# A change to a kernel

A Trainium2 kernel in raw Bass. Each change is traced through the code before it is run; then its result is given, and at the end why.

## The inputs

From the reference program:

~~~python
kernel_name = 'mk_lm_tower_d2_tok_ids512_r4_30dbb5'
~~~

The reference program's inputs, by name, type and shape:

~~~text
x: int32 [8, 500]
fside_BS_value: float32 [8, 500]
L0_tok_emb_table: float32 [15000, 128]
L0_tok_w_val: float32 [500, 128]
L0_tok_b_val: float32 [500, 128]
L0_tok_gamma_g: float32 [128]
L0_tok_beta_g: float32 [128]
L0_tok_gamma_v: float32 [128]
L0_tok_beta_v: float32 [128]
L0_attn_ln_gamma: float32 [128]
L0_attn_ln_beta: float32 [128]
L0_attn_Win: float32 [128, 128]
L0_attn_bin_: float32 [128]
L0_attn_Wout: float32 [128, 128]
L0_attn_bout: float32 [128]
L0_attn_Lambda_re: float32 [32, 64]
L0_attn_Lambda_im: float32 [32, 64]
L0_attn_Bmat: float32 [32, 64]
L0_attn_C_re: float32 [32, 64]
L0_attn_C_im: float32 [32, 64]
L0_attn_Dvec: float32 [32]
L0_ffn_Wr: float32 [128, 8]
L0_ffn_br: float32 [8]
L0_ffn_W1: float32 [8, 128, 512]
L0_ffn_b1: float32 [8, 512]
L0_ffn_W2: float32 [8, 512, 128]
L0_ffn_b2: float32 [8, 128]
L1_attn_Wq: float32 [128, 128]
L1_attn_bq: float32 [128]
L1_attn_Wk: float32 [128, 128]
L1_attn_bk: float32 [128]
L1_attn_Wv: float32 [128, 128]
L1_attn_bv: float32 [128]
L1_attn_Wo: float32 [128, 128]
L1_attn_bo: float32 [128]
L1_attn_samp_idx: int32 [2560]
L1_ffn_g1: float32 [128, 8]
L1_ffn_g2: float32 [8, 128, 8]
L1_ffn_W1: float32 [8, 8, 128, 256]
L1_ffn_b1: float32 [8, 8, 256]
L1_ffn_W2: float32 [8, 8, 256, 128]
L1_ffn_b2: float32 [8, 8, 128]
~~~

## The kernel

This version passes the check below. Parts that the changes do not touch are left out, as marked.

~~~python
from contextlib import ExitStack
import math
import concourse.bass as bass
from concourse import mybir
F32 = mybir.dt.float32
BF16 = mybir.dt.bfloat16
F16 = mybir.dt.float16
# ... lines 8 to 13 stand in the diff
D = 128
B, L = 8, 500
R = 125
J = L // R
NT = B * J
NC, NS, CS = 32, 64, 4
KA, KB = 16, 32
KROW = 1024
GM = L + (J - 1) * R
GROUPS = [(j, lo, hi) for j in range(J) for lo, hi in ((0, 3), (3, 6), (6, 8))]
# ... lines 24 to 27 left out
SPLIT = 5
class Ffn:
    def __init__(self, n, groups, experts, picks, hidden, wide, w1, b1, w2, b2):
        self.n, self.G, self.E, self.K = n, groups, groups * experts, picks
        self.HC = hidden // 128
        self.wide = wide
        self.names = w1, b1, w2, b2
        self.parts = [J * SPLIT, J * (B - SPLIT)] if n else [NT]
        self.part_blocks = [-(-t * R * picks // 128) for t in self.parts]
        self.blocks = sum(self.part_blocks)
        self.tiles = self.blocks + len(self.parts) * (self.E - 1)
        self.VE = len(self.parts) * self.E
        self.tab = self.tiles + 4 if n else self.tiles + 10
        self.turn_at = {self.turn_tile(n): n for n in range(2, self.blocks)}
        self.banks = self.E * NT // 512 or 1
        self.wcols = hidden + self.HC
        self.w1_at = 0 if n else W0_AT
        self.w2_at = self.w1_at + self.E * self.wcols
# ... lines 46 to 54 left out
U, RING = 4, 8
W0_AT = 24576
FFN = [Ffn(0, 1, 8, 2, 512, 8, "L0_ffn_W1", "L0_ffn_b1", "L0_ffn_W2", "L0_ffn_b2"),
       Ffn(1, 8, 8, 4, 256, 72, "L1_ffn_W1", "L1_ffn_b1", "L1_ffn_W2", "L1_ffn_b2")]
W2_EARLY = 16
A_AT = FFN[1].w2_at + W2_EARLY * 256
BIGC = FFN[1].w2_at + FFN[1].E * 256
TAB = FFN[1].tab
FIRST_TILES = FFN[1].part_blocks[0] + FFN[1].E - 1
# ... lines 64 to 68 left out
KEEP = {0: 32, 1: 67}
def ap(t, offset, dims):
    return bass.AP(tensor=t, offset=offset, ap=[list(d) for d in dims])
class Steps:
    def __init__(self, eng, sem):
        self.eng, self.sem, self.n = eng, sem, 0
    def did(self, instruction):
        self.n += 1
        instruction.then_inc(self.sem, 1)
        return self.n
    def then(self, instruction):
        self.did(instruction)
        self.settle()
    def settle(self):
        self.eng.wait_ge(self.sem, self.n)
def bank_plan():
# ... lines 85 to 95 left out
    for f in (0, 1):
# ... lines 97 to 99 left out
        plan += [(f"count{f}", 0, "dve")] + [(f"rank{f}", i, "dve") for i in range(FFN[f].banks)]
# ... lines 101 to 105 left out
        plan += [(f"holder{f}", i, "dve") for i in range(len(FFN[f].parts))] + pairs * f
# ... lines 107 to 114 left out
def tower_kernel(nc, a, out):
# ... lines 116 to 127 left out
    with ExitStack() as ctx:
# ... lines 129 to 133 left out
        def sb(name, shape, dt=F32):
            return ctx.enter_context(nc.sbuf_tensor(name, shape, dt))
        xrows = nc.dram_tensor("xrows", (R * NT, D), F32)
        results = [nc.dram_tensor(f"results{n}", (tiles * 128, D), F32)
                   for n, tiles in enumerate((FFN[0].tiles, FIRST_TILES, FFN[1].tiles - FIRST_TILES))]
# ... lines 139 to 142 left out
        big = sb("big", [128, BIGC])
        h = sb("h", [R, NT, D])
        wide = sb("wide", [128, 3 * NT * D])
# ... lines 146 to 151 left out
        cst = sb("cst", [128, 640])
        ident = cst[:, 0:128]
# ... lines 154 to 158 left out
        ids32 = early[0:NT, 0:R].bitcast(I32)
        ids32f = early[0:NT, 128:128 + R]
        val32 = early[0:NT, 256:256 + R]
        idsT = cst[:, 296:296 + NT].bitcast(I32)
        valT = cst[0:R, 264:264 + NT]
# ... lines 164 to 166 left out
        lnc = sb("lnc", [128, 4])
        rowv = aside[0:1, 9 * D:12 * D].rearrange("p (q d) -> p q d", q=3)
        ones = sb("ones", [128, 128])
        bnst = sb("bnst", [R, 2 * J, 6])
        mv = sb("mv", [R, NT, 2])
        rs = sb("rs", [R, NT])
        rs2 = sb("rs2", [R, NT])
        shift = sb("shift", [R, NT])
        bias3b = sb("bias3b", [3, 2 * D + 8], BF16)
        ssm5 = early[0:NC, 384:384 + 10 * NS].rearrange("c (q r n) -> c q r n", q=5, r=2)
        dskip = cst[0:KA, 232:232 + NC]
        sp5 = early[:, 1024:1024 + 5 * NC].rearrange("p (q c) -> p q c", q=5)
        cc = early[:, 1184:1184 + 2 * NC].rearrange("p (q c) -> p q c", q=2)
        alpha = sb("alpha", [128, 5])
        itI = cst[:, 136:136 + KA + KB].bitcast(I32)
        itF = cst[:, 184:184 + KA + KB]
# ... lines 183 to 195 left out
        ltri = sb("ltri", [128, 128], BF16)
        onesb = sb("onesb", [128, 128], BF16)
        tileno = sb("tileno", [128, TAB], F16)
        tileno_i = xbuf[:, 0:TAB].bitcast(I32)
        tokno = sb("tokno", [R, NT])
        holder = sb("holder", [128, HOLD], I32)
        ecolI = sb("ecolI", [128, 1], I32)
        ecol = sb("ecol", [128, 1])
        em8I = sb("em8I", [R, 8], I32)
        em8 = sb("em8", [R, 8])
# ... lines 206 to 216 stand in the diff
        begins0 = sb("begins", [R, 8])
        sofar0 = sb("sofar", [R, 8], BF16)
        ncol = sb("ncol", [128, 1])
        bbt = aside[0:R, 6 * D:7 * D]
        y = gw
        ys = xbuf[:, 0:8 * 512].rearrange("p (g t) -> p g t", g=8)
        wg = aside[:, 5 * D:6 * D]
        got = [zbuf[:, 2760 + D * n:2760 + D * n + D] for n in range(8)]
        def mask_views(f):
            c = FFN[f]
# ... lines 227 to 254 left out
        cT = cst[0:64, 128:128 + L]
        begins = [begins0[:, :], mask_views(1)["rest"][:, 0:128]]
        sofar = [sofar0[:, :], mask_views(1)["rest"][:, 128:192].bitcast(BF16)]
        over_at = W0_AT + 4 * FFN[1].E * NT // 2 + 256 + 512
        overs = [mask_views(0)["pick"][0:8, 0:FFN[0].tab // 2].bitcast(BF16), big[:, over_at:over_at + TAB // 2].bitcast(BF16)]
# ... lines 260 to 267 left out
        def slot_masks(f, g, part, engine):
            if f == 0:
                return {"dve": (0,), "pool": (1,), "act": (2, 3)}[engine]
# ... lines 271 to 273 left out
            return late[engine]
        def columns(c, part):
            if c.n == 0:
                return 0, HOLD
            first = sum(c.part_blocks[:part])
            return first, first + c.part_blocks[part]
        tail = big[:, A_AT:W0_AT]
        tail_at = 0
        def take(n, rows_=128):
# ... lines 283 to 285 left out
            assert tail_at <= W0_AT - A_AT
            return t
        uz = take(512)
        wqT, wkT, wvT, woT = (take(128) for _ in range(4))
# ... lines 290 to 303 left out
        batch_row, chosen = take(1, 64), take(1, 64).bitcast(I32)
# ... lines 305 to 322 left out
        PHASES = ((0, 6), (6, B))
# ... lines 324 to 332 left out
        class Ring:
            def __init__(self, c):
                o = 128 * KEEP[1] if c.n else NT * D
                def take(n, w):
                    nonlocal o
                    r = [wide[:, o + w * i:o + w * i + w] for i in range(n)]
                    o += n * w
                    assert o <= 3 * NT * D
                    return r
                self.blocks = wide[:, 0:128 * KEEP[c.n]]
                self.w1 = take(U, c.wcols)
                o = max(o, 2 * NT * D)
                self.rows, self.hid = take(RING, 128), take(2, 128 * c.HC)
                self.res = take(RING, 128)
                self.res2 = [wide[:, o - 256 * n:o - 256 * n + 256].rearrange("p (o d) -> p o d", o=2) for n in range(RING // 2, 0, -1)]
        block = ctx.enter_context(nc.Block())
# ... lines 349 to 355 left out
        def load_weights(eng, c):
            w1, b1, w2, _ = c.names
            g = "g e" if c.n else "e"
            src = a[w1].rearrange("g e d h -> (g e) d h") if c.n else a[w1]
            src2 = a[w2].rearrange("g e h d -> (g e) h d") if c.n else a[w2]
            w1v = big[:, c.w1_at:c.w1_at + c.E * c.wcols].rearrange("p (e w) -> p e w", e=c.E)
            w2v = big[:, c.w2_at:c.w2_at + c.E * c.HC * D].rearrange("p (e k d) -> p e k d", e=c.E, k=c.HC)
            hid = 128 * c.HC
            step = 8 if c.n else 4
            early = W2_EARLY if c.n else c.E
            for e in range(0, c.E, step):
                eng.dma_start(w1v[:, e:e + step, 0:hid], src[e:e + step].rearrange("e d h -> d e h")).then_inc(S(f"w{c.n}_ld"), 16)
                if e < early:
                    for i in range(e, e + step):
# ... lines 370 to 393 stand in the diff
        def earlier_rows(c, u):
            return 16 * len(range(u % RING, FFN[0].blocks, RING)) if c.n else 0
        def stored(c, tiles, u):
            return 16 * (len(range(u, tiles, RING)) + 1)
        def pick_of(n):
            b, i = n // 16, n % 16
            return i // J, J * b + i % J
        def store_rows(sp, c):
            sp.wait_ge(S(f"x{c.n + 1}_act"), B if c.n else B // 2)
# ... lines 403 to 406 left out
        def expert_dma(sp, c):
            p = f"f{c.n}_"
            if c.n:
                w2v = big[:, c.w2_at:c.w2_at + c.E * c.HC * D].rearrange("p (e k d) -> p e k d", e=c.E, k=c.HC)
                src2 = a[c.names[2]].rearrange("g e h d -> (g e) h d")
                sp.wait_ge(S("emptied_dve"), nth[at["outa", 1]])
                for i in range(W2_EARLY, c.E):
                    if i == (W0_AT - c.w2_at) // 256:
                        sp.wait_ge(S("f1_placed"), 1)
                    sp.dma_start(w2v[:, i], src2[i].rearrange("(k h) d -> h k d", k=c.HC)).then_inc(S("w1_late"), 16)
            ring = Ring(c)
# ... lines 418 to 421 left out
            def tiles(first_tile, count):
                for u in range(1, count, 2):
                    sp.wait_ge(S(p + "res_ready"), first_tile + (u + 3))
                    sp.dma_start(pair(first_tile // 2 + u // 2),
                                 ring.res2[u // 2]).then_inc(S(p + f"res_st{u - 1}"), 16)
            for i in range(c.tiles // RING):
                tiles(i * RING, RING)
            rest = c.tiles % RING
            tiles(c.tiles - rest, rest)
            for u in range(0, RING, 2):
                sp.wait_ge(S(p + f"res_st{u}"), 16 * (c.tiles // RING + (u < rest) + 1))
            sp.wait_ge(S(p + "w1_ready"), c.tiles + 5)
            sp.wait_ge(S(p + "hid_dve"), c.tiles + 3)
            sp.wait_ge(S(p + "hid_act"), c.tiles + 3)
            sp.sem_inc(S(p + "results_in"), 1)
        def expert_vector(dve, c, combine_pick):
            p, ring, v = f"f{c.n}_", Ring(c), nc.vector
            w1v = big[:, c.w1_at:c.w1_at + c.E * c.wcols]
            half = c.HC // 2
            hid = 128 * c.HC
            def stage(w1, u):
                v.tensor_copy(ring.w1[u % U], w1v[:, bass.ds(w1, c.wcols)]).then_inc(S(p + "w1_ready"), 1)
            def turn(n):
                kept = 128 * (n % KEEP[c.n])
                v.tensor_copy(ring.blocks[:, kept:kept + 128], ps[:, n % 2, 0:128]).then_inc(S(p + "blocks_in"), 1)
            def rectify(u):
                w = ring.w1[u % U]
                for k in range(half, c.HC):
                    last = v.tensor_scalar(ring.hid[u % 2][:, 128 * k:128 * k + 128], ps[:, 4 + u % 2, 128 * k:128 * k + 128],
                                           w[:, hid + k:hid + k + 1], 0.0, ALU.add, ALU.max)
                last.then_inc(S(p + "hid_dve"), 1)
# ... lines 453 to 471 stand in the diff
                        dve.wait_ge(S(p + "turned"), n + 1)
# ... lines 473 to 481 stand in the diff
            for i in range(0, c.tiles, RING):
                tiles(i, min(RING, c.tiles - i))
            words.free()
        def expert_scalar(act, c):
            p, ring, s = f"f{c.n}_", Ring(c), nc.scalar
            half, hid = c.HC // 2, 128 * c.HC
            def rectify(u):
                w = ring.w1[u % U]
                for k in range(half):
                    last = s.activation(ring.hid[u % 2][:, 128 * k:128 * k + 128], ps[:, 2 + u % 2, 128 * k:128 * k + 128],
# ... lines 492 to 495 left out
            for u in range(0, RING, 2):
# ... lines 497 to 500 left out
            def tiles(first_tile, count):
                for u in range(count):
                    act.wait_ge(S(p + "hid_filled"), first_tile + (u + 4))
                    rectify(u + 1)
                    act.wait_ge(S(p + "res_filled"), first_tile + (u + 3))
                    if u % 2 == 0:
                        act.wait_ge(S(p + f"res_st{u}"), first_tile * (16 // RING) + 16)
                    s.copy(ring.res[u], ps[:, 6 + u % 2, 0:D]).then_inc(S(p + "res_ready"), 1)
            for i in range(c.tiles // RING):
                tiles(i * RING, RING)
            tiles(c.tiles // RING * RING, c.tiles % RING)
        def expert_tensor(pe, c):
            p, ring, t = f"f{c.n}_", Ring(c), nc.tensor
            w2v = big[:, c.w2_at:c.w2_at + c.E * c.HC * D]
            def turn(u):
                t.transpose(ps[:, u % 2, 0:128], ring.rows[u % RING], ident).then_inc(S(p + "turned"), 1)
            def first(u, kept):
                turned = ring.blocks[:, bass.ds(kept, 128)]
                for k in range(c.HC):
                    last = t.matmul(ps[:, (2 if k < c.HC // 2 else 4) + u % 2, 128 * k:128 * k + 128], ring.w1[u % U][:, 128 * k:128 * k + 128],
                                    turned, start=True, stop=True)
                last.then_inc(S(p + "hid_filled"), 1)
            def second(w2, u):
                w = w2v[:, bass.ds(w2, c.HC * D)]
                for k in range(c.HC):
# ... lines 526 to 532 stand in the diff
            turn(0)
            pe.wait_ge(S("row_ld1"), 16 + earlier_rows(c, 1))
            turn(1)
            pe.wait_ge(S(p + "w1_ready"), 3)
            pe.wait_ge(S(p + "blocks_in"), 1)
            first(0, 0)
# ... lines 539 to 544 stand in the diff
                        pe.wait_ge(S(f"row_ld{n % RING}"), 16 * (n // RING) + 16 + earlier_rows(c, n))
                        pe.wait_ge(S(p + "blocks_in"), n - 1)
                        turn(n)
# ... lines 548 to 559 stand in the diff
        def attention_dma(sp):
            sp.wait_ge(S("emptied_dve"), nth[at["cntrow", 0]])
            every = stack[6 * DK:SROWS].rearrange("p w o h t -> p w (o h t)")
            sp.dma_start(every[:, 0, :].rearrange("p (n t) -> p n t", t=R),
                         onesb[0:1, 0:R].unsqueeze(1).broadcast_to([1, 2 * H * J, R])).then_inc(S("mask_in"), 16)
            sp.dma_start(every[:, 1, :].rearrange("p (n t) -> p n t", t=L),
                         maskrow.unsqueeze(1).broadcast_to([1, 2 * H, L])).then_inc(S("mask_in"), 16)
            def store_part(b, n, ready):
                sp.wait_ge(S(ready), b + 1)
                sp.dma_start(ap(parts_d, (b * 6 + n) * D * L, [[L, D], [3 * D * L, 2], [1, L]]),
# ... lines 570 to 589 left out
        @block.sync
        def _(sp):
            def load(dst, src, sem):
                sp.dma_start(dst, src).then_inc(S(sem), 16)
            load(ids32[:, :], a["x"].rearrange("b (j p) -> (b j) p", p=R), "ld_ids")
            load(val32[:, :], a["fside_BS_value"].rearrange("b (j p) -> (b j) p", p=R), "ld_ids")
            load(wv, a["L0_tok_w_val"].rearrange("(j p) d -> p j d", p=R), "ld_wv")
            load(bv, a["L0_tok_b_val"].rearrange("(j p) d -> p j d", p=R), "ld_wv")
            for q, n in enumerate(["Lambda_re", "Lambda_im", "C_re", "C_im", "Bmat"]):
                for r in range(2):
                    load(ssm5[:, q, r, :], a["L0_attn_" + n], "ld_ssm")
            sp.wait_ge(S("dskip_zero"), 1)
            load(dskip[KA - 1:KA, :], a["L0_attn_Dvec"].rearrange("(o n) -> o n", o=1), "ld_ssm")
            for q, n in enumerate(["gamma_g", "beta_g", "gamma_v", "beta_v"]):
                load(rows[:, q, :], a["L0_tok_" + n].partition_broadcast(R), "ld_val")
            load(wsm[:, 0, :], a["L0_attn_Win"], "ld_w")
            load(wsm[:, 1, :], a["L0_attn_Wout"], "ld_w")
            load(lnc[:, 0:1], a["L0_attn_ln_gamma"].rearrange("(d o) -> d o", o=1), "ld_w")
            load(lnc[:, 1:2], a["L0_attn_ln_beta"].rearrange("(d o) -> d o", o=1), "ld_w")
            load(rowv[:, 0, :], a["L0_attn_bin_"].rearrange("(o d) -> o d", o=1), "ld_w")
            load(bias3[:, 0:D], a["L0_attn_bout"].partition_broadcast(3), "ld_bias")
            load(bias3[:, D:2 * D], a["L1_attn_bo"].partition_broadcast(3), "ld_bias")
            load(bias3[:, 2 * D:], a["L0_ffn_br"].partition_broadcast(3), "ld_bias")
            load(wr[:, 0, 0:8], a["L0_ffn_Wr"], "ld_router")
            load(wr[:, 1, 0:8], a["L1_ffn_g1"], "ld_router")
            load(wr[:, 1, 8:72].rearrange("p (g e) -> p g e", g=8), a["L1_ffn_g2"].rearrange("g d e -> d g e"), "ld_router")
            load(b1r[0:32, 0, :], a["L0_ffn_b1"].rearrange("e (k h) -> (e k) h", k=4), "ld_router")
            load(b1r[:, 1, :], a["L1_ffn_b1"].rearrange("g e (k h) -> (g e k) h", k=2), "ld_router")
            load(b2[0:8, 0, :], a["L0_ffn_b2"], "ld_router")
            load(b2[:, 1, :], a["L1_ffn_b2"].rearrange("g e d -> (g e) d"), "ld_router")
# ... lines 620 to 629 left out
            load_weights(sp, FFN[0])
            for w, n in enumerate("qkvo"):
                load(wraw[:, w, :], a["L1_attn_W" + n].rearrange("(h d) i -> d h i", h=H) if w < 2 else a["L1_attn_W" + n], "ld_attn")
                load(arow[:, w, :], a["L1_attn_b" + n].rearrange("(o d) -> o d", o=1), "ld_attn")
            load(sidx.bitcast(I32), a["L1_attn_samp_idx"].rearrange("(p s) -> p s", p=128), "ld_attn")
            load_weights(sp, FFN[1])
            for f in (0, 1):
                store_rows(sp, FFN[f])
                expert_dma(sp, FFN[f])
                if f == 0:
                    attention_dma(sp)
            for b in range(B):
                sp.wait_ge(S("f1_combined"), FFN[1].K * J * (b + 1))
# ... lines 643 to 645 left out
        @block.gpsimd
        def _(pool):
# ... lines 648 to 658 left out
            for col, top, bot in ((0, math.pi / 2, 0.0), (1, 0.0, -math.pi / 2), (2, math.pi / 2, math.pi)):
                me.then(gp.memset(alpha[0:64, col:col + 1], top))
# ... lines 661 to 667 left out
            me.did(gp.iota(tokno[:, :].bitcast(I32), pattern=[[1, NT]], base=-MIDROW, channel_multiplier=NT))
            me.did(gp.iota(tileno_i, pattern=[[1, TAB]], base=0, channel_multiplier=0))
            me.did(gp.iota(ecolI[:, :], pattern=[[0, 1]], base=0, channel_multiplier=1))
            me.settle()
            me.then(gp.iota(ecolI[64:128, :], pattern=[[0, 1]], base=64 - 1 + FFN[1].part_blocks[0], channel_multiplier=1))
            gp.iota(em8I[:, :], pattern=[[1, 8]], base=-8, channel_multiplier=0).then_inc(S("iota2_ready"), 1)
            pool.wait_ge(S("ids_ready"), 1)
            for t in range(NT):
                gp.indirect_dma_start(tbuf[:, D * t:D * t + D], None, a["L0_tok_emb_table"],
                                      bass.IndirectOffsetOnAxis(ap=idsT[:, t:t + 1], axis=0)
# ... lines 678 to 691 left out
            me.did(gp.iota(i500.bitcast(I32), pattern=[[1, L]], base=0, channel_multiplier=0))
            me.did(gp.iota(batch_row.bitcast(I32), pattern=[[0, 1]], base=0, channel_multiplier=1))
            me.then(gp.memset(own16, 1.0))
            me.then(gp.affine_select(out=own16, in_=own16, compare_op=ALU.is_ge, fill=0.0, base=0,
                                     pattern=[[-DK, H]], channel_multiplier=1))
            gp.affine_select(out=own16, in_=own16, compare_op=ALU.is_ge, fill=0.0, base=DK - 1,
                             pattern=[[DK, H]], channel_multiplier=-1).then_inc(S("aconst_ready"), 1)
            for f in (0, 1):
                c = FFN[f]
                q = f"f{f}_"
# ... lines 702 to 718 left out
                ring = Ring(c)
                for j in range(c.blocks):
                    if j == c.part_blocks[0]:
                        wait_evac(pool, f"holder{f}", 1)
                    if j >= RING:
                        pool.wait_ge(S(q + "turned"), j - RING + 1)
                    gp.indirect_dma_start(ring.rows[j % RING], None, xrows[:, :],
                                          bass.IndirectOffsetOnAxis(ap=holder[:, j:j + 1], axis=0)
                                          ).then_inc(S(f"row_ld{j % RING}"), 16)
                def take_pick(n):
# ... lines 729 to 731 left out
                    gp.indirect_dma_start(ring.rows[n % 8], None, results[1 if n < FIRST_PICKS else 2][:, :],
                                          bass.IndirectOffsetOnAxis(ap=place[f][:, k, t:t + 1], axis=0)
                                          ).then_inc(S(f"got{n % 8}"), 16)
                if f:
                    pool.wait_ge(S(q + "turned"), c.blocks)
                    for u in range(0, RING, 2):
# ... lines 738 to 741 left out
                def first_rest(b):
                    pool.wait_ge(S("part1_ready"), b + 1)
                    gp.tensor_tensor(out=qk_rest, in0=qk_rest, in1=parts[:, :, 0, :], op=ALU.subtract).then_inc(S("rest_ready"), 1)
                def second_rest(b):
                    pool.wait_ge(S("part2_ready"), b + 1)
                    pool.wait_ge(S("rest_ready"), b + 1)
                    gp.tensor_tensor(out=parts[:, :, 2, :], in0=qk_rest, in1=parts[:, :, 1, :], op=ALU.subtract).then_inc(S("parts_ready"), 1)
                def gather(n):
# ... lines 750 to 755 left out
                    gp.indirect_dma_start(got[n % 8], None, results[f][:, :],
                                          bass.IndirectOffsetOnAxis(ap=place[f][:, k, t:t + 1], axis=0)
# ... lines 758 to 765 left out
                if f == 0:
# ... lines 767 to 787 left out
                    for ph in range(2):
                        n = phase(ph)[1]
                        pool.wait_ge(S("chosen_ready"), ph + 1)
                        gp.indirect_dma_start(picked[0:n, :], None, xattn[:, :], bass.IndirectOffsetOnAxis(ap=chosen[0:n, :], axis=0)
# ... lines 792 to 795 left out
        @block.vector
        def _(dve):
# ... lines 798 to 817 left out
            def logits(f, b):
                c, m = FFN[f], mask_views(f)
# ... lines 820 to 830 left out
            def route(c, me, dve):
                f, m = c.n, mask_views(c.n)
                TT, TS = v.tensor_tensor, v.tensor_scalar
                q = f"f{f}_"
# ... lines 835 to 843 left out
                def top(src, hot, n, best, index):
# ... lines 845 to 860 left out
                if f == 0:
                    me.did(v.tensor_copy(m["rest"][:, 0:256], m["lg"]))
                    top(lg, oh[0], 1, small(0, 1), small(2, 1))
                    without(lg, oh[0], flat)
                    top(lg, oh[1], 1, small(1, 1), small(2, 1))
                    r = m["rest"][:, 0:256].rearrange("p (i e t) -> p i e t", i=1, e=8)
                    me.did(TT(out=r, in0=r, in1=over_e(small(0, 1), 1), op=ALU.subtract))
                    TT(out=small(1, 1), in0=small(1, 1), in1=small(0, 1), op=ALU.subtract).then_inc(S("soft_in"), 1)
# ... lines 869 to 879 left out
                else:
                    le = m["le"].rearrange("p (g e t) -> p g e t", g=8, e=8)
                    tmp = m["tmp"].rearrange("p (g e t) -> p g e t", g=8, e=8)
                    top(lg, oh[0], 1, small(0, 1), small(12, 1))
                    without(lg, oh[0], flat)
                    top(lg, oh[1], 1, small(1, 1), small(13, 1))
# ... lines 886 to 891 left out
                    top(rest, eh[0], 2, small(4, 2), small(14, 2))
                    without(rest, eh[0], flat)
                    top(rest, eh[1], 2, small(6, 2), small(16, 2))
                    me.did(TT(out=small(10, 2), in0=small(6, 2), in1=small(4, 2), op=ALU.subtract))
                    TT(out=small(1, 1), in0=small(1, 1), in1=small(0, 1), op=ALU.subtract).then_inc(S("soft_in"), 1)
                    dve.wait_ge(S("soft_out"), 2)
                    me.did(TS(small(0, 1), small(1, 1), 1.0, None, ALU.add))
                    me.then(TS(small(4, 2), small(10, 2), 1.0, None, ALU.add))
# ... lines 900 to 937 left out
                TT(out=m["before"], in0=m["upto"], in1=m["members"], op=ALU.subtract).then_inc(S(q + "counted"), 1)
                wait_bank(dve, f"count{f}")
                pc = bank(at[f"count{f}", 0])
                last_block = ncol[0:c.VE, :]
                me.did(TS(last_block, pc[0:c.VE, 128:129], 127.0, 1.0 / 128.0, ALU.add, ALU.mult))
                if f:
                    me.did(v.tensor_copy(begin[:, 1:c.E], pc[0:R, 0:c.E - 1]))
                    emptied(TS(begin[:, c.E + 1:c.VE], pc[0:R, c.E:c.VE - 1], 128.0 * c.part_blocks[0], None, ALU.add))
                else:
                    emptied(v.scalar_tensor_tensor(begin[:, 1:c.E], tileno[0:R, 1:c.E], float(SPAN), pc[0:R, 0:c.E - 1], ALU.mult, ALU.add))
                me.settle()
                me.then(TS(last_block, last_block, 127.0 / 256.0, MAGIC, ALU.subtract, ALU.add))
                me.then(TS(last_block, last_block, MAGIC, 1.0, ALU.subtract, ALU.max))
                TS(overs[f], tileno[0:c.VE, 0:c.tab], ecol[0:c.VE, :], last_block, ALU.subtract, ALU.is_ge).then_inc(S(q + "counted"), 1)
                dve.wait_ge(S("emptied_dve"), nth[at[f"count{f}", 0]])
                ne = c.E // c.banks
                for i in range(c.banks):
# ... lines 955 to 958 left out
                    for n, part in enumerate(c.parts):
                        at_ = c.E * n + ne * i
                        last = TT(out=slots[:, w].rearrange("p (e t) -> p e t", t=NT)[:, :, lo:lo + part],
                                  in0=bank(at[f"rank{f}", i])[0:R, 0:ne * NT].rearrange("p (e t) -> p e t", t=NT)[:, :, lo:lo + part],
                                  in1=begin[:, at_:at_ + ne].unsqueeze(2).broadcast_to([R, ne, part]), op=ALU.add)
                        lo += part
                        if lo < NT:
                            me.did(last)
                    emptied(last)
                wait_bank(dve, f"expert{f}")
                tab = c.tab
                one, block, wrap, second = (m["tmp"][0:1, tab * n:tab * n + tab] if f else
# ... lines 971 to 993 stand in the diff
                        me.then(TT(out=m["tmp"], in0=flat(oh[k]), in1=S_, op=ALU.mult))
                        me.then(v.tensor_reduce(out=sm[:, k, :], in_=m["tmp"].rearrange("p (e t) -> p t e", t=NT), axis=AX.X, op=ALU.add))
                else:
                    s4 = S_.bitcast(I16)[:, 0:2048].rearrange("p (g e t) -> p g e t", g=8, e=8)
                    w16, rest16 = m["tmp"].bitcast(I16)[:, 0:2048], m["rest"].bitcast(I16)[:, 0:512]
                    for i in range(2):
                        hot_g = hotb[:, 256 * i:256 * i + 256].rearrange("p (g t) -> p g t", g=8).unsqueeze(2).broadcast_to([R, 8, 8, NT])
                        me.then(TT(out=w16.rearrange("p (g e t) -> p g e t", g=8, e=8), in0=s4, in1=hot_g, op=ALU.mult))
                        me.then(TT(out=w16[:, 0:1024], in0=w16[:, 0:1024], in1=w16[:, 1024:2048], op=ALU.add))
# ... lines 1003 to 1010 left out
                of, within = sm[:, 4:4 + c.K, :], sm[:, 8:8 + c.K, :]
                if f:
                    experts = of.rearrange("p (i j) t -> p j i t", i=2)
                    groups_first = sm[:, 8:10, :]
                    lo = J * SPLIT
                    me.did(TS(groups_first[:, :, 0:lo], sm[:, 12:14, 0:lo], 8.0, 72.0, ALU.mult, ALU.add))
                    me.then(TS(groups_first[:, :, lo:], sm[:, 12:14, lo:], 8.0, 72.0 + c.E - 1 - FIRST_TILES, ALU.mult, ALU.add))
                    for j in range(2):
                        me.did(TT(out=experts[:, j], in0=groups_first, in1=sm[:, 14 + 2 * j:16 + 2 * j, :], op=ALU.add))
                    me.settle()
                else:
                    me.then(TS(of, sm[:, 0:c.K, :], (SPAN - 1) / 2.0, 1.0 / SPAN, ALU.subtract, ALU.mult))
                    me.then(TS(of, of, MAGIC, None, ALU.add))
                    me.then(TS(of, of, MAGIC, None, ALU.subtract))
                    me.then(v.scalar_tensor_tensor(sm[:, 0:c.K, :], of, -float(SPAN), sm[:, 0:c.K, :], ALU.mult, ALU.add))
                me.then(v.scalar_tensor_tensor(place[f][0:R, 0:c.K, :], of, 128.0, sm[:, 0:c.K, :], ALU.mult, ALU.add))
                me.then(TS(of, sm[:, 0:c.K, :], 63.5, 1.0 / 128.0, ALU.subtract, ALU.mult))
                me.then(TS(of, of, MAGIC, None, ALU.add))
                me.then(TS(of, of, MAGIC, None, ALU.subtract))
                v.scalar_tensor_tensor(within, of, -128.0, sm[:, 0:c.K, :], ALU.mult, ALU.add).then_inc(S(q + "placed"), 1)
                hot_slot, hot_tile, _ = hot_views(f)
                dve.wait_ge(S(q + "placed"), 1)
                def take_holder(part):
                    lo, hi = columns(c, part)
                    wait_bank(dve, f"holder{f}", part)
                    emptied(TS(holder[:, lo:hi], bank(at[f"holder{f}", part])[:, 0:hi - lo], float(MIDROW), None, ALU.add))
                for g, (part, k, b) in enumerate(hot_groups(c)):
# ... lines 1038 to 1040 left out
                    for j in slot_masks(f, g, part, "dve"):
                        t = J * b + j
                        me.did(TS(hot_slot[:, g % 2, j], tileno[0:R, 0:128], sm[:, 8 + k, t:t + 1], None, ALU.is_equal))
                    me.settle()
                    for j in range(J):
                        t = J * b + j
                        last = TS(hot_tile[:, g % 2, j, 0:hi - lo], tileno[0:R, lo:hi], sm[:, 4 + k, t:t + 1], tokno[:, t:t + 1], ALU.is_equal, ALU.mult)
# ... lines 1048 to 1055 left out
            TT, TS = v.tensor_tensor, v.tensor_scalar
# ... lines 1057 to 1084 left out
            def attention_weights(me, dve):
                dve.wait_ge(S("ld_attn"), 16 * 9)
                dve.wait_ge(S("aconst_ready"), 1)
                me.did(v.tensor_copy(i500, i500.bitcast(I32)))
                me.did(v.tensor_copy(qk_bias.rearrange("p w (d h) -> p w d h", h=H), arow[:, 0:2, :].rearrange("p w (h d) -> p w d h", h=H)))
                me.did(v.tensor_reduce(out=own8, in_=ident.rearrange("p (d h) -> p h d", h=H), axis=AX.X, op=ALU.add))
                me.then(v.tensor_copy(batch_row, batch_row.bitcast(I32)))
                me.then(TS(batch_row, batch_row, (H - 1) / 2.0, 1.0 / H, ALU.subtract, ALU.mult))
                me.then(TS(batch_row, batch_row, MAGIC, None, ALU.add))
                me.did(TS(batch_row, batch_row, MAGIC, float(L), ALU.subtract, ALU.mult))
                me.then(v.tensor_copy(sidf, sidx.bitcast(I32)))
                me.then(TS(shi, sidf, 0.0, float(L), ALU.is_lt, ALU.mult))
                me.then(TT(out=sidf, in0=sidf, in1=shi, op=ALU.add))
                me.then(TS(sidf, sidf, 0.0, float(L - 1), ALU.max, ALU.min))
                me.then(TS(shi, sidf, float(R), None, ALU.is_ge))
                for k in range(2, J):
                    me.then(v.scalar_tensor_tensor(shi, sidf, float(R * k), shi, ALU.is_ge, ALU.add))
                me.then(v.scalar_tensor_tensor(slo, shi, -float(R), sidf, ALU.mult, ALU.add))
# ... lines 1103 to 1116 left out
                emptied(TS(maskrow, bank(at["cntrow", 0])[0:1, 0:L], 0.0, -1e30, ALU.is_equal, ALU.mult))
            def combine(b):
                for i in range(J * FFN[0].K):
                    n = J * FFN[0].K * b + i
# ... lines 1121 to 1126 left out
                dve.wait_ge(S("f0_combined"), FFN[0].K * J * (b + 1))
            taken = Ring(FFN[1]).rows
# ... lines 1129 to 1135 left out
            def attention(me, dve):
                for b in range(3):
                    combine(b)
                    variance(h, b, b + 1)
                    if b == 1:
                        dve.wait_ge(S("part1_ready"), 1)
                        TT(out=qk_rest, in0=qk_rest, in1=parts[:, :, 0, :], op=ALU.subtract).then_inc(S("rest_ready"), 1)
                        dve.wait_ge(S("part2_ready"), 1)
                        dve.wait_ge(S("rest_ready"), 1)
                        TT(out=parts[:, :, 2, :], in0=qk_rest, in1=parts[:, :, 1, :], op=ALU.subtract).then_inc(S("parts_ready"), 1)
# ... lines 1146 to 1193 left out
            def index(me, dve, ph):
# ... lines 1195 to 1197 left out
                TS(chosen[0:n, :], i8f[0:n, :], batch_row[0:n, :], float(L * PHASES[ph][0]), ALU.add, ALU.add).then_inc(S("chosen_ready"), 1)
# ... lines 1199 to 1206 left out
            def take_u(dve, ph):
                lo, n = phase(ph)
                first = uz.offset + (72 if ph == 0 else 64) * PHASES[ph][0]
                take_piece(dve, "u", ph, lambda p: v.tensor_copy(
                    bass.AP(tensor=uz.tensor, offset=first, ap=[list(uz.ap[0]), [72, n // H], [1, H]]),
                    p[:, 0:n].rearrange("p (b h) -> p b h", h=H)))
            def shift_scores(me, dve, ph):
# ... lines 1214 to 1221 left out
                TS(nmx[0:n, :], nmx[0:n, :], -SCALE, None, ALU.mult).then_inc(S("nmx_ready"), 1)
            def take_att(me, dve, ph):
# ... lines 1224 to 1229 left out
                TS(att[0:n, :], att[0:n, :], asum[0:n, :], None, ALU.mult).then_inc(S("att_ready"), 1)
# ... lines 1231 to 1236 left out
            def take_ctx(me, dve, ph):
# ... lines 1238 to 1247 left out
                TS(ctxb[:, b0:b0 + nb, :], ctxv[:, b0:b0 + nb].unsqueeze(2).broadcast_to([128, nb, R]), bcol[:, 2:3], None, ALU.add
# ... lines 1249 to 1282 left out
            def add_context(b):
# ... lines 1284 to 1286 left out
                row = bank(at["outa", i])[0:R, D * k:D * k + D].unsqueeze(1).broadcast_to([R, J, D])
                me.did(TT(out=hv, in0=row, in1=hv, op=ALU.add))
# ... lines 1289 to 1300 left out
            me.then(v.tensor_copy(tokno[:, :], tokno[:, :].bitcast(I32)))
# ... lines 1302 to 1310 left out
            for j in range(J):
                me.did(v.scalar_tensor_tensor(wvb[:, j, :], wv[:, j, :], wbm[:, 0, j, 0:1], bv[:, j, :], ALU.subtract, ALU.mult))
# ... lines 1313 to 1347 left out
            me.then(v.tensor_scalar(qn, qn, MAGIC, None, ALU.subtract))
# ... lines 1349 to 1358 left out
            for j in range(J):
                v.scalar_tensor_tensor(bvg[:, j, :], bv[:, j, :], wbm[:, 1, j, 0:1], rows[:, 2, :], ALU.subtract, ALU.mult
                                       ).then_inc(S("bvg_ready"), 1)
            for j in range(J):
                me.did(v.scalar_tensor_tensor(wvg[:, j, :], wv[:, j, :], wbm[:, 0, j, 0:1], rows[:, 2, :], ALU.subtract, ALU.mult))
            me.settle()
            dve.wait_ge(S("bvg_ready"), J)
            v.tensor_copy(cst[0:1, 128:129], valT[0:1, 0:1]).then_inc(S("values_read"), 1)
# ... lines 1367 to 1373 left out
            me.then(v.tensor_tensor(out=pa, in0=pa, in1=pa2, op=ALU.subtract))
# ... lines 1375 to 1381 left out
            v.tensor_copy(cst[:, 512:640], lnc[:, 1:2].broadcast_to([128, 128])).then_inc(S("wg_ready"), 1)
# ... lines 1383 to 1438 left out
            me.then(v.tensor_tensor(out=rest3, in0=bias3, in1=part3, op=ALU.subtract))
# ... lines 1440 to 1442 left out
            me.then(v.tensor_tensor(out=rest3, in0=rest3, in1=part3, op=ALU.subtract))
# ... lines 1444 to 1461 left out
            for f in (0, 1):
                c = FFN[f]
                q = f"f{f}_"
# ... lines 1465 to 1486 left out
                w1v = big[:, c.w1_at:c.w1_at + c.E * c.wcols].rearrange("p (e w) -> p e w", e=c.E)
                emptied(v.tensor_copy(w1v[:, :, 128 * c.HC:], bank(at[f"b1T{f}", 0])[:, 0:c.E * c.HC].rearrange("p (e k) -> p e k", e=c.E)))
# ... lines 1489 to 1496 left out
                else:
                    inside = len([n for n in range(c.tiles - COMBINE_AT) if n % COMBINE_STEP])
                    assert inside <= FIRST_PICKS
# ... lines 1500 to 1509 left out
        @block.scalar
        def _(act):
# ... lines 1512 to 1515 left out
            def gates_turned(f, b):
                wait_bank(act, f"cT{f}", b)
                emptied(s.copy(cT[0:FFN[f].E, :], bank(at[f"cT{f}", b])[0:FFN[f].E, 0:L]))
# ... lines 1519 to 1521 left out
            def normalize(n, b, src, dst, done):
                act.wait_ge(S("scales_ready"), n + 1)
                for t in range(J * b, J * b + J):
                    last = s.activation(dst[:, t, :], src[:, t, :], ACT.Identity, bias=shift[:, t:t + 1], scale=rs[:, t:t + 1])
# ... lines 1526 to 1539 left out
            for b in range(B):
                for t in range(J * b, J * b + J):
                    last = s.activation(vw[:, t, :], bvg[:, t % J, :], ACT.Identity, scale=val_root[:, t:t + 1])
# ... lines 1543 to 1565 left out
            for f in (0, 1):
                c = FFN[f]
# ... lines 1568 to 1587 left out
                hot_slot, _, far = hot_views(f)
                for g, (part, k, b) in enumerate(hot_groups(c)):
# ... lines 1590 to 1592 left out
                    for j in masks:
                        t = J * b + j
                        me.did(s.activation(far[:, g % 2, j - J // 2], tileno[0:R, 0:128], ACT.Abs, bias=sm[:, 8 + k, t:t + 1], scale=-1.0))
                    me.settle()
                    s.activation(hot_slot[:, g % 2, masks[0]:], far[:, g % 2, masks[0] - J // 2:], ACT.Relu, bias=ones[0:R, 0:1],
                                 scale=-1.0).then_inc(S(f"f{f}_hot_slot_act"), 1)
# ... lines 1599 to 1604 left out
                if f == 0:
# ... lines 1606 to 1608 left out
                    for b in range(B):
# ... lines 1610 to 1614 left out
                        s.activation(xbar[:, b:b + 1], p[:, 0:1], ACT.Identity, scale=1.0 / NSAMP).then_inc(S("front_read"), 1)
                        p = front_bank(b, 2)
                        me.then(s.activation(kcol[:, b:b + 1], p[:, 0:1], ACT.Identity, bias=bcol[:, 1:2]))
                        s.activation(kcol[:, b:b + 1], kcol[:, b:b + 1], ACT.Identity, bias=bcol[:, 1:2], scale=-1.0
                                     ).then_inc(S("front_read"), 1)
                        act.wait_ge(S("front_read"), 5 * b + 3)
                        if 2 <= b < B - 1:
                            for i in range(J * FFN[0].K):
                                n = J * FFN[0].K * (b + 1) + i
                                k, tile = i // J, J * (b + 1) + i % J
                                act.wait_ge(S(f"got{n % 8}"), 16 * (n // 8 + 1))
                                s.activation(got[n % 8][0:R, :], got[n % 8][0:R, :], ACT.Identity,
                                             scale=gate[0][:, k, tile:tile + 1]).then_inc(S("weighted"), 1)
# ... lines 1628 to 1640 left out
                    for stage in range(2):
                        n = phase(stage)[1]
                        act.wait_ge(S("nmx_ready"), stage + 1)
# ... lines 1644 to 1658 left out
        def _(pe):
# ... lines 1660 to 1906 left out
            for f in (0, 1):
# ... lines 1908 to 1950 left out
                hot_slot, hot_tile, _ = hot_views(f)
# ... lines 1952 to 1967 left out
                for g, (part, k, group_batch) in enumerate(hot_groups(c)):
# ... lines 1969 to 1971 left out
                    first = g == (c.K * SPLIT if part else 0)
# ... lines 1973 to 2000 left out
                pe.wait_ge(S(q + "res_ready"), c.tiles + 2)
                pe.wait_ge(S(q + "hid_dve"), c.tiles + 3)
                pe.wait_ge(S(q + "hid_act"), c.tiles + 3)
# ... lines 2004 to 2027 left out
~~~

## The check

Each version is built for the chip and then run in the instruction-level simulator with its race detector on. The run must end, and the outputs must be finite and agree with the reference within bounds. A version can fail by a data race, a semaphore race, a deadlock, NaN or inf, wrong values, a read of memory that it has not written, or a refusal by the build. The simulator fills memory that was never written with NaN and refuses most reads of bytes that still belong to an earlier tile.

## Change 1, to the kernel above

~~~diff
--- before.py
+++ after.py
@@ -8,6 +8,7 @@
 I32 = mybir.dt.int32
 I16 = mybir.dt.int16
 U32 = mybir.dt.uint32
+U8 = mybir.dt.uint8
 ALU = mybir.AluOpType
 ACT = mybir.ActivationFunctionType
 AX = mybir.AxisListType
@@ -206,11 +207,11 @@
         wr = sb("wr", [128, 2, 72])
         b2 = sb("b2", [64, 2, D])
         b1r = sb("b1r", [128, 2, 128])
-        table = sb("table", [1, 2 * TAB], I32)
+        table = sb("table", [1, 4 * TAB], U8)
         w0 = 2 * FFN[0].tab
-        assert 2 * w0 <= 2 * TAB <= 512
-        tile_tables = [table[0:1, 0:w0], cst[0:1, 128:128 + 2 * TAB].bitcast(I32)]
-        stage_tables = [table[0:1, w0:2 * w0], table[0:1, 0:2 * TAB]]
+        assert w0 % 16 == 0 and w0 + FFN[0].tab <= TAB
+        tile_tables = [table[0:1, 0:w0], table[0:1, TAB:3 * TAB]]
+        stage_tables = [table[0:1, w0:w0 + FFN[0].tab], table[0:1, 3 * TAB:4 * TAB]]
         place = [sb("place", [128, 4, NT], I32)] * 2
         gate = [sb("gate", [R, 4, NT])] * 2
         sm = sb("sm", [R, 18, NT])
@@ -370,24 +371,16 @@
                         eng.dma_start(w2v[:, i], src2[i].rearrange("(k h) d -> h k d", k=c.HC)).then_inc(S(f"w{c.n}_ld"), 16)
         def weight_loads(c):
             return c.E // (8 if c.n else 4) + (W2_EARLY if c.n else 8)
-        def pairs_of(engine, table, tau, n, top_a, top_b):
-            _, words = nc.values_load_multi_w_load_instructions(
-                table[0:1, bass.ds(tau * 2, 2 * n)], engines=[engine], min_val=0, max_val=max(top_a, top_b),
-                skip_runtime_bounds_check_because="the tables hold clipped numbers of experts and places in the ring")
-            def within(word, top):
-                return nc.s_assert_within(word, 0, top, skip_runtime_bounds_check_because="the tables hold clipped numbers")
-            return [within(w, top_a) for w in words[0::2]], [within(w, top_b) for w in words[1::2]]
         class Words:
-            def __init__(self, engine, p, table, first, top_a, top_b):
-                self.engine, self.table, self.first, self.tops = engine, table, first, (top_a, top_b)
-                self.regs = [engine.alloc_register(f"{p}word{n}") for n in range(2 * RING)]
-                for u in range(0, RING, 2):
-                    self.load(0, u)
-            def load(self, first_tile, u):
-                self.engine.reg_load(self.regs[2 * u:2 * u + 4], self.table[0:1, bass.ds((first_tile + (self.first + u)) * 2, 4)])
-            def value(self, u, which):
-                word = self.engine.snap(self.regs[2 * u + which], min_val=0, max_val=max(self.tops))
-                return nc.s_assert_within(word, 0, self.tops[which], skip_runtime_bounds_check_because="the tables hold clipped numbers")
+            def __init__(self, engine, p, count, tops):
+                self.engine, self.tops = engine, tops
+                self.regs = [engine.alloc_register(f"{p}word{n}") for n in range(count)]
+            def load(self, row, at_, count):
+                self.engine.reg_load(self.regs[0:count], row[0:1, at_:at_ + count])
+            def value(self, n, which, scale):
+                word = self.engine.snap(self.regs[n], min_val=0, max_val=max(self.tops))
+                word = nc.s_assert_within(word, 0, self.tops[which], skip_runtime_bounds_check_because="the tables hold clipped numbers")
+                return word * scale
             def free(self):
                 for r in self.regs:
                     self.engine.free_register(r)
@@ -453,19 +446,20 @@
             dve.sem_inc(S(p + "w1_ready"), 2)
             dve.sem_inc(S(p + "hid_dve"), 2)
             dve.wait_ge(S(f"w{c.n}_ld"), 16 * weight_loads(c))
-            w1, _ = pairs_of(mybir.EngineType.DVE, stage_tables[c.n], 0, 2, (c.E - 1) * c.wcols, (KEEP[c.n] - 1) * 128)
-            words = Words(dve, p, stage_tables[c.n], 2, (c.E - 1) * c.wcols, (KEEP[c.n] - 1) * 128)
+            words = Words(dve, p, RING, (c.E - 1, KEEP[c.n] - 1))
+            words.load(tile_tables[c.n], 0, RING)
             dve.wait_ge(S("bank_filled"), nfill[at[f"holder{c.n}", len(c.parts) - 1]])
             stage(0, 0)
             dve.wait_ge(S(p + "turned"), 1)
             v.tensor_copy(ring.blocks[:, 0:128], ps[:, 0, 0:128]).then_inc(S(p + "blocks_in"), 1)
-            stage(w1[0], 1)
+            stage(words.value(2, 0, c.wcols), 1)
             dve.wait_ge(S(p + "turned"), 2)
             v.tensor_copy(ring.blocks[:, 128:256], ps[:, 1, 0:128]).then_inc(S(p + "blocks_in"), 1)
-            stage(w1[1], 2)
+            stage(words.value(4, 0, c.wcols), 2)
             dve.wait_ge(S(p + "hid_filled"), 3)
             rectify(0)
             def tiles(first_tile, count):
+                words.load(stage_tables[c.n], first_tile, count)
                 for u in range(count):
                     if first_tile + u in c.turn_at:
                         n = c.turn_at[first_tile + u]
@@ -473,9 +467,7 @@
                         turn(n)
                     dve.wait_ge(S(p + "hid_filled"), first_tile + (u + 4))
                     rectify(u + 1)
-                    stage(words.value(u, 0), u + 3)
-                    if u % 2 and first_tile + u + RING < c.tiles:
-                        words.load(first_tile + RING, u - 1)
+                    stage(words.value(u, 0, c.wcols), u + 3)
                     n = first_tile + u - COMBINE_AT
                     if c.n and n >= 0 and n % COMBINE_STEP:
                         combine_pick(n - n // COMBINE_STEP - 1)
@@ -526,7 +518,7 @@
                     last = t.matmul(ps[:, 6 + u % 2, 0:D], ring.hid[u % 2][:, 128 * k:128 * k + 128],
                                     w[:, D * k:D * k + D], start=k == 0, stop=k == c.HC - 1)
                 last.then_inc(S(p + "res_filled"), 1)
-            words = Words(pe, p, tile_tables[c.n], 0, (c.E - 1) * c.HC * D, (KEEP[c.n] - 1) * 128)
+            words = Words(pe, p, 2 * RING, (c.E - 1, KEEP[c.n] - 1))
             pe.sem_inc(S(p + "hid_filled"), 2)
             pe.sem_inc(S(p + "res_filled"), 2)
             pe.wait_ge(S("row_ld0"), 16 + earlier_rows(c, 0))
@@ -539,6 +531,7 @@
             if c.n:
                 pe.wait_ge(S("w1_late"), 16 * (c.E - W2_EARLY))
             def tiles(first_tile, count):
+                words.load(tile_tables[c.n], 2 * first_tile, 2 * count)
                 for u in range(count):
                     if first_tile + u in c.turn_at:
                         n = c.turn_at[first_tile + u]
@@ -548,12 +541,10 @@
                     if first_tile + u + 1 < c.tiles:
                         pe.wait_ge(S(p + "blocks_in"), c.blocks_for(first_tile + u + 1))
                     pe.wait_ge(S(p + "w1_ready"), first_tile + (u + 4))
-                    first(u + 1, words.value(u, 1))
+                    first(u + 1, words.value(2 * u + 1, 1, 128))
                     pe.wait_ge(S(p + "hid_dve"), first_tile + (u + 3))
                     pe.wait_ge(S(p + "hid_act"), first_tile + (u + 3))
-                    second(words.value(u, 0), u)
-                    if u % 2 and first_tile + u + RING < c.tiles:
-                        words.load(first_tile + RING, u - 1)
+                    second(words.value(2 * u, 0, c.HC * D), u)
             for i in range(0, c.tiles, RING):
                 tiles(i, min(RING, c.tiles - i))
             words.free()
@@ -971,23 +962,19 @@
                                             (m["tmp"][0:1, 0:tab] if n == 0 else m["rest"][0:1, tab * n - tab:tab * n]) for n in range(4))
                 emptied(TS(one, bank(at[f"expert{f}", 0])[0:1, 0:tab], float(c.VE - 1), None, ALU.min))
                 dve.wait_ge(S("emptied_dve"), nth[at[f"expert{f}", 0]])
-                keep = KEEP[f]
+                keep = float(KEEP[f])
                 numbers = tileno[0:1, 0:tab]
-                tiles_, stages_ = (t_.rearrange("o (t w) -> o t w", w=2) for t_ in (tile_tables[f], stage_tables[f]))
+                tiles_ = tile_tables[f].rearrange("o (t w) -> o t w", w=2)
+                me.did(TT(out=block, in0=numbers, in1=one, op=ALU.subtract))
                 if f:
-                    me.did(TT(out=block, in0=numbers, in1=one, op=ALU.subtract))
                     me.then(TS(second, one, float(c.E), None, ALU.is_ge))
                     me.did(TT(out=block, in0=block, in1=second, op=ALU.add))
                     me.then(v.scalar_tensor_tensor(one, second, -float(c.E), one, ALU.mult, ALU.add))
-                else:
-                    me.did(TT(out=block, in0=numbers, in1=one, op=ALU.subtract))
-                me.did(TS(tiles_[:, :, 0], one, float(c.HC * D), None, ALU.mult))
-                me.did(TS(stages_[:, 0:tab - 1, 0], one[:, 1:tab], float(c.wcols), None, ALU.mult))
-                me.then(TS(wrap, numbers, float(keep), -128.0 * keep, ALU.is_ge, ALU.mult))
-                me.did(v.scalar_tensor_tensor(stages_[:, :, 1], numbers, 128.0, wrap, ALU.mult, ALU.add))
+                me.did(v.tensor_copy(tiles_[:, :, 0], one))
+                me.did(v.tensor_copy(stage_tables[f][:, 0:tab - 3], one[:, 3:tab]))
                 me.settle()
-                me.then(TS(wrap, block, float(keep), -128.0 * keep, ALU.is_ge, ALU.mult))
-                me.then(v.scalar_tensor_tensor(tiles_[:, 0:tab - 1, 1], block[:, 1:tab], 128.0, wrap[:, 1:tab], ALU.mult, ALU.add))
+                me.then(TS(wrap, block, keep, -keep, ALU.is_ge, ALU.mult))
+                me.then(TT(out=tiles_[:, 0:tab - 1, 1], in0=block[:, 1:tab], in1=wrap[:, 1:tab], op=ALU.add))
                 S_ = m["slot"]
                 if f == 0:
                     for k in range(2):
~~~

### Trace

1. The hunks, in order.
- `U8` is added.
- `table` becomes `[1, 4 * TAB]` U8. `tile_tables` and `stage_tables` are new views of it, the layer 1 tile table leaves `cst`, and the assert is new.
- `pairs_of` is removed. `Words` takes a count, loads on request and multiplies in `value`.
- `expert_vector`: the prologue reads `tile_tables` in place of `pairs_of`. One `words.load` of `stage_tables` runs per `tiles` call, and the look-ahead load is removed.
- `expert_tensor`: 16 registers, one load of `2 * count` bytes per call, and no load in the constructor.
- `route`: the tables take unscaled numbers, the stage table is shifted by 3, and its second column is no longer written.

2. Sizes. R = 125, J = 4, NT = 32.
- Layer 0: blocks = ceil(32·125·2/128) = 63, tiles = 70, tab = 80, w0 = 160.
- Layer 1: parts [20, 12], part_blocks = [79, 47], blocks = 126, tiles = 126 + 2·63 = 252, TAB = 256.
- Assert: 160 % 16 = 0 and 240 <= 256, so it holds.
- Byte ranges in the 1024-byte `table`: tile0 0..159, stage0 160..239, tile1 256..767, stage1 768..1023. The four are disjoint. `table` shrinks from 2048 bytes.

3. Are the new operands legal? `v.tensor_copy(tiles_[:, :, 0], one)` and the last `TT` write U8 into SBUF with step 2. The Trainium skill, "SBUF — State Buffer", states that a 1-byte dtype may start at any address, which covers the odd start of `tiles_[:, 0:tab - 1, 1]`. For `reg_load` from a U8 row, with up to 16 registers and starts such as byte 160 + 8i, the Trainium skill does not say. This stays open as a possible refusal, not as a finding.

4. Which bytes does `route` write?
- `tiles_[:, :, 0]`: all tab even bytes.
- `tiles_[:, 0:tab - 1, 1]`: odd bytes of entries 0..tab-2, so bytes 159 and 767 stay unwritten.
- `stage_tables[f][:, 0:tab - 3]`: entries 0..76 in layer 0 and 0..252 in layer 1.

5. Does any load reach an unwritten byte?
- DVE prologue: `words.load(tile_tables[c.n], 0, RING)` reads bytes 0..7, entries 0..3, both columns written.
- DVE loop, layer 0: calls at 0, 8, ..., 64. The last has count 6 and reads 64..69, below 77.
- DVE loop, layer 1: the last call is at 248 with count 4 and reads 248..251, below 253.
- PE, layer 0: the last call reads bytes 128..139, entries 64..69, below 79.
- PE, layer 1: bytes 496..503, entries 248..251, below 255.
Every loaded byte has a writer.

6. Do the stage indices match? Before, `stages_[t, 0]` held `one[t+1]·wcols`. `w1[0]` and `w1[1]` were `one[1]` and `one[2]`, and the loop with `first = 2` read entry tile+2, which is `one[tile+3]`, into `stage(..., u + 3)`. Now registers 2 and 4 are the even bytes of entries 1 and 2, which are `one[1]` and `one[2]`. Loop entry t holds `one[t+3]`. For tile 0 that is `one[3]`, for tile 32 `one[35]`, for tile 69 `one[72]`, with 72 < 80. In layer 1, tile 251 gives `one[254]`. The factor `c.wcols` is applied in `value`: at most 7·516 = 3612, or 63·258 = 16254, each the start of the last expert's columns.

7. PE indices. `first(u + 1, words.value(2 * u + 1, 1, 128))` takes the odd byte of entry t, which is `block[t+1] + wrap[t+1]`, times 128. The old word was `128·block - 128·keep·(block >= keep)`, the same product. `second(words.value(2 * u, 0, c.HC * D), u)` takes `one[t]` times 512 or 256, equal to the old `one·float(c.HC * D)`.

8. Do the numbers fit a byte? `one` is clipped by `ALU.min` to VE-1 and, in layer 1, reduced by 64 where it is at least 64, so it lies in 0..7 or 0..63. The odd byte is one wrap of `block`. At the end of layer 0, with `one` clipped at 7, t+1 = 70 gives 63 - 32 = 31 = KEEP-1. In layer 1, t+1 = 252 with `one` = 127 gives 252 - 127 + 1 = 126 and 126 - 67 = 59 <= 66. The unread tail is at most 79 - 7 - 32 = 40 and 129 - 67 = 62. A negative value needs `one[t]` above t (plus `second`). `overs` sets `tileno - ecol >= last_block` with `last_block` at least 1 by `ALU.max`, so row e counts at tile t only when t > `ecol`. For `ecol` = e the count cannot exceed t. The matmul that forms the sum is left out.

9. Ordering inside `route`. `me.did(TT(out=block ...))` now stands before `if f`. For f = 1, `me.then(TS(second ...))` settles it before `block` is read again, and `me.then(scalar_tensor_tensor(one ...))` settles both updates before the two copies read `one`. For f = 0, `me.settle()` after the copies covers `block` before `wrap` reads it. The removed first write of `wrap` takes no cross-engine wait with it. The even-byte copy is settled before the odd-byte `TT`, which is itself a `me.then`. All table writes are complete before `me.then(TT(out=m["tmp"] ...))` overwrites the space of `one`.

10. Are the loads ordered after the writes? On DVE, the loads follow the `me.then` waits of step 9 in the same stream. On PE, the first load moved later, from the constructor into `tiles(0, 8)`, after `pe.wait_ge(S(p + "w1_ready"), 3)`. The count 3 needs the 2 from `sem_inc` plus `stage(0, 0)`, which DVE issues after `route` has settled the tables. That wait closes the question without any omitted line.

11. Can a later write hit bytes still being loaded? Layer 1's `route` writes 256..767 and 768..1020. PE and DVE read only 0..239 for layer 0. No overlap exists. Moving the table out of `cst[0:1, 128:640]` removes a sharing with `cT`.

12. Register reuse. Each `tiles` call reloads `regs[0:count]` after every `value` of the previous call has been taken in program order on that engine. In the prologue, registers 2 and 4 are consumed by `stage` before `tiles(0, 8)` reloads them. Short calls use u < count, so registers above `count` (DVE) or `2 * count` (PE) are never snapped. Whether `word * scale` needs extra registers beyond the limit cannot be counted from the printed lines. DVE holds 8 instead of 16.

13. Semaphores. No `then_inc`, `sem_inc` or `wait_ge` is added or removed. The count on `me` changes, but `Steps.settle` waits on its own running `n`. `emptied` calls and `nth` are untouched, which leaves every cross-engine count as it was.

14. Weighing. No printed line gives a race, an unwritten read, a wrong index or a stuck wait. The riskiest new access is PE's `words.load(tile_tables[c.n], 2 * first_tile, 2 * count)`. It is ordered by `pe.wait_ge(S(p + "w1_ready"), 3)` and kept inside written bytes by `tiles_[:, 0:tab - 1, 1]`, since tiles + 1 < tab. What remains is possible only: first a build refusal of a 16-register byte load, then a different reading of byte elements into registers. Neither follows from a printed line, so the forecast is that this version passes.

Verdict before the run: it passes the check (chance of passing: 62 in 100).

### Result

The version passed the check. It also gave the right result on a Trainium2 chip.

## Why change 1 passed

A near version read memory that it had not written, or went out of bounds:

~~~text
RuntimeError: Attempt to read data for sbuf tensor table (id: 31) accessed memory that's partially uninitialized
~~~

From that version to this one:

~~~diff
--- before.py
+++ after.py
@@ -376,6 +376,6 @@
                 self.engine, self.tops = engine, tops
                 self.regs = [engine.alloc_register(f"{p}word{n}") for n in range(count)]
-            def load(self, row, at_):
-                self.engine.reg_load(self.regs, row[0:1, at_:at_ + len(self.regs)])
+            def load(self, row, at_, count):
+                self.engine.reg_load(self.regs[0:count], row[0:1, at_:at_ + count])
             def value(self, n, which, scale):
                 word = self.engine.snap(self.regs[n], min_val=0, max_val=max(self.tops))
@@ -448,5 +448,5 @@
             dve.wait_ge(S(f"w{c.n}_ld"), 16 * weight_loads(c))
             words = Words(dve, p, RING, (c.E - 1, KEEP[c.n] - 1))
-            words.load(tile_tables[c.n], 0)
+            words.load(tile_tables[c.n], 0, RING)
             dve.wait_ge(S("bank_filled"), nfill[at[f"holder{c.n}", len(c.parts) - 1]])
             stage(0, 0)
@@ -460,5 +460,5 @@
             rectify(0)
             def tiles(first_tile, count):
-                words.load(stage_tables[c.n], first_tile)
+                words.load(stage_tables[c.n], first_tile, count)
                 for u in range(count):
                     if first_tile + u in c.turn_at:
@@ -532,5 +532,5 @@
                 pe.wait_ge(S("w1_late"), 16 * (c.E - W2_EARLY))
             def tiles(first_tile, count):
-                words.load(tile_tables[c.n], 2 * first_tile)
+                words.load(tile_tables[c.n], 2 * first_tile, 2 * count)
                 for u in range(count):
                     if first_tile + u in c.turn_at:
~~~

The tightest place is the last `tiles` call of layer 1. `c.tiles` is 252, so it starts at tile 248 with `count` 4, and the tables hold 256 entries. `route` leaves the tails unwritten. `stage_tables[f][:, 0:tab - 3]` ends at entry 252. `tiles_[:, 0:tab - 1, 1]` skips the odd byte of entry 255, which is byte 511 of the tile table.

`row[0:1, at_:at_ + count]` keeps the loads short of those bytes. DVE reads stage entries 248..251, and PE with `2 * count` reads bytes 496..503.

The near version loaded `len(self.regs)` bytes every time. DVE read entries 248..255, of which 253..255 have no writer. PE read bytes 496..511, and 511 has no writer. Both lie in `table`, matching "partially uninitialized". The message names neither engine, so either load is likely the one reported. Layer 0 was safe even with full loads: entries 64..71 against 0..76 written, and bytes 128..143 against the gap at 159.

The rule comes from the message: a load that covers an unwritten byte is refused, even when its register is never snapped. The ranges, and that those registers are never snapped, come from the code. The near version on a chip: not run. This version gave the right result there.

The trace in hindsight. Step 5 decided it: it ran each last call with the real `count` against step 4's written ranges.

Step 11 is false in "writes 256..767": byte 767 is unwritten, so the range is 256..766. Step 10 is false in "without any omitted line": the calls that put `route` before `expert_vector` on DVE are left out. Step 8 rested on the left-out matmul and covered only `ecol` = e, while `ecolI[64:128, :]` has another base. Step 14 credited `tiles_[:, 0:tab - 1, 1]`; that line leaves the gap, and `2 * count` avoids it. Step 13's first sentence holds only outside `me`: each `me.did` and `me.then` carries a `then_inc`, and `route` has two fewer of them per layer.

The build and the chip run settle the open doubts for this kernel: the 16-register U8 `reg_load`, one byte per register, and the register count.

To carry over. When a change loads a table into registers in fixed-size groups, compare the byte range of the last, short group with the slices that write the table. Do this for each layer and engine, and include bytes whose registers are never used.
